# A change to a kernel

A Trainium2 kernel in raw Bass for eight cores. Each change is traced through the code before it is run; then its result is given, and at the end why.

## The inputs

From the reference program:

~~~python
kernel_name = 'mk_seq_postln_d1_jaxref_1024_450b25'
~~~

The reference program's inputs, by name, type and shape, before any split over the cores:

~~~text
L0_attn_input_tensor: float32 [8, 4096, 1024]
L0_attn_ln_gamma: float32 [1024]
L0_attn_ln_beta: float32 [1024]
L0_attn_W_in: float32 [1024, 4232]
L0_attn_b_in: float32 [4232]
L0_attn_A_log: float32 [8]
L0_attn_D_skip: float32 [8]
L0_attn_dt_bias: float32 [8]
L0_attn_W_out: float32 [2048, 1024]
L0_attn_b_out: float32 [1024]
L0_ffn_U1: float32 [1024, 256]
L0_ffn_V1: float32 [256, 4096]
L0_ffn_b1: float32 [4096]
L0_ffn_U2: float32 [4096, 256]
L0_ffn_V2: float32 [256, 1024]
L0_ffn_b2: float32 [1024]
~~~

## The kernel

This version passes the check below. Parts that the changes do not touch are left out, as marked.

~~~python
import numpy as np
from contextlib import ExitStack
import concourse.bass as bass
import concourse.mybir as mybir
from concourse.bass import AP
from concourse.bass_utils import run_bass_kernel_spmd
F32 = mybir.dt.float32
I32 = mybir.dt.int32
AF = mybir.ActivationFunctionType
ALU = mybir.AluOpType
D = 1024
SEQ = 4096
HEADS = 8
T = 512
NT = SEQ // T
NC = 4
EPS = 1e-5
RING = 6
WZ, WX, WO, WU2, WU1, WV1, WV2, WP = 0, 16, 32, 48, 56, 58, 66, 68
TZ, TX, TO = WZ, WX, WO
TP = 48
PAIR = {1: 4, 2: 5, 3: 3, 4: 0, 5: 1, 6: 6, 7: 2}
RAW = {1: 0, 2: 2, 6: 3}
COMB = {4: 0, 5: 1, 7: 2, 3: 3}
def build_nc():
    nc = bass.Bass("TRN2", target_bir_lowering=False)
    ctx = ExitStack()
    def din(name, shape):
        return nc.dram_tensor(name, shape, F32, kind="ExternalInput")
    dx = din("x", [SEQ, D])
    dxf = din("xf", [8, 128, SEQ])
    dw = din("wst", [84, 128, 1024])
# ... lines 33 to 50 left out
    dout = nc.dram_tensor("out", [SEQ, D], F32, kind="ExternalOutput")
    dscr = nc.dram_tensor("scr", [2, 8, T], F32, kind="Internal")
    dwt = nc.dram_tensor("wt", [64, 128, 1024], F32, kind="Internal")
    def sb(name, *shape):
        return ctx.enter_context(nc.sbuf_tensor(name, list(shape), F32))
    uT = [sb("uT0", 128, 8, T), sb("uT1", 128, 8, T)]
# ... lines 57 to 59 left out
    xs = [sb("xs0", 128, NC, 512), sb("xs1", 128, NC, 512)]
    M = [sb("M0", 128, 2, 2, 384), sb("M1", 128, 2, 2, 384)]
    W = sb("W", 128, 2, 384)
    abc = sb("abc", 128, 2, T)
    S = sb("S", 128, 4608)
    MV = [sb("MV0", 128, T), sb("MV1", 128, T)]
# ... lines 66 to 71 left out
    PT = sb("PT", 128, 2, T)
    Hs = sb("Hs", 128, 4, T)
    bxb = sb("bxb", 128, 2048)
    bob = sb("bob", 128, 1024)
    b2b = sb("b2b", 128, 1024)
# ... lines 77 to 102 left out
    wT = dtl
    su = [S[:, i * 1024:(i + 1) * 1024].rearrange("p (a b) -> p a b", a=4) for i in range(3)]
    sy = [S[:, 3072 + i * 512:3072 + (i + 1) * 512].rearrange("p (a b) -> p a b", a=2) for i in range(3)]
    hp = [S[:, 3072 + i * 768:3072 + (i + 1) * 768].rearrange("p (a b) -> p a b", a=3) for i in range(2)]
    tw = [S[:, i * 2048:(i + 1) * 2048].rearrange("p (a b) -> p a b", a=4) for i in range(2)]
    tw += [uT[1][:, i * 4:(i + 1) * 4, :] for i in range(2)]
    Wf = xst[1]
    Rb, Mb = xst[0][:, 0:512], xst[0][:, 512:1024]
    QT = PT
    PS = ctx.enter_context(nc.psum_tensor("PS", [128, 4096], F32))
    def ps(bank, n=512, off=0, p0=0, pn=128):
        return PS[p0:p0 + pn, bank * 512 + off:bank * 512 + off + n]
    def sem(name):
        return ctx.enter_context(nc.semaphore(name))
    pe_lnb, pe_dt, pe_bc, pe_z, pe_atm, pe_btm, pe_g = (
        sem(n) for n in ("pe_lnb", "pe_dt", "pe_bc", "pe_z", "pe_atm", "pe_btm", "pe_g"))
    pe_t, pe_p, pe_h, pe_q, pe_f, pe_xs, pe_y, pe_hinc, pe_o = (
        sem(n) for n in ("pe_t", "pe_p", "pe_h", "pe_q", "pe_f", "pe_xs", "pe_y", "pe_hinc", "pe_o"))
    pe_zp, pe_xp, pe_op = (sem(n) for n in ("pe_zp", "pe_xp", "pe_op"))
    v_u = sem("v_u")
    v_pro, v_st, v_dg, v_na, v_bc, v_a, v_stk, v_gb = (
        sem(n) for n in ("v_pro", "v_st", "v_dg", "v_na", "v_bc", "v_a", "v_stk", "v_gb"))
    v_x1T, v_e, v_mv, v_m, v_qt, v_xs, v_f, v_out, v_g, v_h, v_o, v_x1 = (
        sem(n) for n in ("v_x1T", "v_e", "v_mv", "v_m", "v_qt", "v_xs", "v_f", "v_out", "v_g", "v_h",
                         "v_o", "v_x1"))
    v_zc, v_xp, v_op, v_s3, v_sy, v_su, v_hp = (
        sem(n) for n in ("v_zc", "v_xp", "v_op", "v_s3", "v_sy", "v_su", "v_hp"))
    s_pro, s_l, s_w, s_z, s_e, s_mv, s_p, s_gelu, s_rm, s_uT, s_zc = (
        sem(n) for n in ("s_pro", "s_l", "s_w", "s_z", "s_e", "s_mv", "s_p", "s_gelu", "s_rm", "s_uT", "s_zc"))
    g_bw, g_b2, g_tw = (sem(n) for n in ("g_bw", "g_b2", "g_tw"))
    d_res, d_out, d_scr, d_r, d_xf, d_abc = (
        sem(n) for n in ("d_res", "d_out", "d_scr", "d_r", "d_xf", "d_abc"))
    d_xst = [sem("d_xst%d" % i) for i in range(2)]
    d_tl, d_ts = ([sem("%s%d" % (n, i)) for i in range(4)] for n in ("d_tl", "d_ts"))
    d_w = [sem("d_w%d" % i) for i in range(RING)]
    d_late, d_xf0 = sem("d_late"), sem("d_xf0")
    d_row = [sem("d_row%d" % i) for i in range(NC)]
    n_res, n_late = 12, 6
    d_ts_all = [16 * (6 + 4)] * 4
    def zbase(j, q):
        return 28 * (j - 1) + 7 * q
    def xbase(j, g):
        return 14 * (j - 1) + 7 * g
    def z_weights(j, q, ns):
        return [((dw, WZ + 4 * q + RAW[n]) if n in RAW else (dwt, TZ + 4 * q + COMB[n]), pe_zp, zbase(j, q) + n)
                for n in ns]
    def o_weights(j, q, ns):
        return [((dw, WO + 4 * q + RAW[n]) if n in RAW else (dwt, TO + 4 * q + COMB[n]), pe_op, zbase(j, q) + n)
                for n in ns]
    def x_weights(j, g, ns):
        out = []
        for n in ns:
            for h in range(2):
                if n in RAW:
                    place = (dw, WX + 8 * g + 4 * h + RAW[n])
                else:
                    place = (dwt, TX + 8 * g + 4 * h + COMB[n])
                out.append((place, pe_xp, xbase(j, g) + n))
        return out
    first, rest = (1, 2, 3, 4), (5, 6, 7)
    stream = []
    for q in range(4):
        stream += [((dw, WZ + 4 * q + 2 * kh + fh), pe_z, 4 * q + 2 * fh + 2) for fh in range(2) for kh in range(2)]
        stream += [((dw, WX + 8 * (q // 2) + 4 * h + 2 * kh + q % 2), pe_xs, 4 * q + 4)
               for kh in range(2) for h in range(2)]
        if q:
            stream += [((dw, WO + 4 * (q - 1) + i), pe_o, 4 * q) for i in range(4)]
    stream += [((dw, WO + 12 + i), pe_o, 16) for i in range(4)]
    n_first = len(stream)
    for j in range(1, NT + 1):
        if j < NT:
            stream += z_weights(j, 0, first + rest)
        stream += [((dw, WU1 + i), pe_p, 2 * j) for i in range(2)]
        for p in range(16):
            if p % 2 == 0:
                stream += [((dw, WV1 + p // 2), pe_h, 32 * (j - 1) + 2 * p + 4)]
            if p:
                stream += [((None, p - 1), pe_q, 16 * (j - 1) + p)]
        stream += [((None, 15), pe_q, 16 * j)]
        if j < NT:
            stream += x_weights(j, 0, (1,))
        stream += [((dw, WV2 + i), pe_f, 4 * j) for i in range(2)]
        if j < NT:
            stream += x_weights(j, 0, first[1:] + rest) + z_weights(j, 1, first + rest)
            stream += o_weights(j, 0, first + rest) + z_weights(j, 2, first + rest)
            stream += x_weights(j, 1, first + rest) + o_weights(j, 1, first + rest)
            stream += z_weights(j, 3, first + rest)
            stream += o_weights(j, 2, first + rest) + o_weights(j, 3, first + rest)
    landings, landed = [0] * RING, []
    for n, ((tensor, _), _, _) in enumerate(stream):
        landings[n % RING] += 16 if tensor else 32
        landed.append(landings[n % RING])
    def sync_program(e):
# ... lines 196 to 199 left out
        ):
            e.dma_start(out=dst, in_=src).then_inc(d_res, 16)
        for n, ((tensor, place), _, _) in enumerate(stream):
            if n == n_first:
                for i in range(4):
                    e.wait_ge(d_ts[i], d_ts_all[i])
            if n == RING:
                for dst, src in (
                    (mask[:], dmask.ap()), (Dbc[:], AP(ddsk, 0, [[0, 128], [1, 8]])),
                    (bxb[:], AP(dbx, 0, [[0, 128], [1, 2048]])), (bob[:], AP(dbo, 0, [[0, 128], [1, 1024]])),
                    (b2b[:], AP(db2, 0, [[0, 128], [1, 1024]])), (b1[:], db1.ap()),
                ):
                    e.dma_start(out=dst, in_=src).then_inc(d_late, 16)
            if n >= RING:
                _, done, count = stream[n - RING]
                e.wait_ge(done, count)
            if tensor is None:
                e.dma_start(out=ring[:, n % RING, 0:512],
                            in_=AP(dwt, (TP + place) * 131072, [[1024, 128], [1, 512]])).then_inc(d_w[n % RING], 16)
                e.dma_start(out=ring[:, n % RING, 512:896],
                            in_=AP(dw, (WP + place) * 131072, [[1024, 128], [1, 384]])).then_inc(d_w[n % RING], 16)
                continue
            e.dma_start(out=ring[:, n % RING], in_=AP(tensor, place * 131072, [[1024, 128], [1, 1024]])).then_inc(
                d_w[n % RING], 16)
        e.wait_ge(d_out, 16 * NC * NT)
    def tensor_program(e):
        taken = 0
        def slot():
            nonlocal taken
            n = taken
            taken += 1
            e.wait_ge(d_w[n % RING], landed[n])
            return ring[:, n % RING]
        def ln_broadcast(j):
            e.wait_ge(v_dg, j + 1)
            if j == 1:
                e.wait_ge(v_h, 3)
            elif j:
                e.wait_ge(v_f, 4 * (j - 1))
            e.matmul(ps(6), ones[:, 0:128], Wf[:, 0:512], start=True, stop=True)
            e.matmul(ps(7), ones[:, 0:128], Wf[:, 512:1024], start=True, stop=True).then_inc(pe_lnb, 1)
        def dt_and_bc(j):
            if j == 0:
                for k in range(8):
                    e.wait_ge(s_uT, k + 1)
                    dt = e.matmul(ps(6, p0=32 * (k % 4), pn=8), wdt[:, k, :], uT[0][:, k, :], start=(k < 4), stop=(k >= 4))
                    bc = e.matmul(ps(7), wbc[:, k, :], uT[0][:, k, :], start=(k == 0), stop=(k == 7))
                dt.then_inc(pe_dt, 1)
                bc.then_inc(pe_bc, 1)
                return
            e.wait_ge(s_uT, 8 * j + 8)
            e.wait_ge(v_h, 8 * j)
            for k in range(8):
                mm = e.matmul(ps(6, p0=32 * (k % 4), pn=8), wdt[:, k, :], uT[j % 2][:, k, :], start=(k < 4), stop=(k >= 4))
            mm.then_inc(pe_dt, 1)
            for k in range(8):
                mm = e.matmul(ps(7), wbc[:, k, :], uT[j % 2][:, k, :], start=(k == 0), stop=(k == 7))
            mm.then_inc(pe_bc, 1)
        def z_group(q):
            for i in range(4):
                n = 4 * q + i
                if i % 2 == 0:
                    w = [slot(), slot()]
                if i >= 2 or q == 1:
                    e.wait_ge(s_z, n - 1)
                elif q >= 2:
                    e.wait_ge(v_o, 4 * (q - 2) + 3)
                for k in range(8):
                    o = (k % 4) * 256 + (i % 2) * 128
                    mm = e.matmul(ps(i % 2), w[k // 4][:, o:o + 128], uT[0][:, k, :], start=(k == 0), stop=(k == 7))
                mm.then_inc(pe_z, 1)
        def operand(n, a, combined, k, half):
            if n in (1, 2):
                return a[:, k + half * (n - 1), 0:256]
            if n in (5, 7):
                return a[:, k + (half if n == 7 else 0), 256:512]
            return combined[{4: 0, 3: 1, 6: 2}[n]][:, k, :]
        def z_product(j, q, n):
            a, x = ((0, 2) if q == 3 else (2, 0))
            bank = a if n in (1, 3, 5, 7) else x
            sc, vc = 16 * (j - 1) + 4 * q, 12 * (j - 1) + 3 * q
            if n == 3 and q == 0:
                e.wait_ge(v_su, j)
            if n == 5 and q == 0:
                e.wait_ge(v_s3, j)
            if n >= 3:
                done, count = {3: (s_zc, sc + 1), 4: (v_zc, vc + 1), 5: (s_zc, sc + 2),
                               6: (s_zc, sc + 3), 7: (v_zc, vc + 2)}[n]
                e.wait_ge(done, count)
            elif q == 0 and j == 1:
                e.wait_ge(v_o, 16)
            elif q == 0:
                e.wait_ge(v_op, zbase(j, 0) - 2 + n)
            elif q == 1:
                e.wait_ge(v_xp, xbase(j, 0) + 5 + n)
            else:
                e.wait_ge(v_op, zbase(j, q - 2) + 5 + n)
            w = slot()
            for i in range(2):
                for k in range(4):
                    mm = e.matmul(ps(bank, 256, i * 256), w[:, k * 256 + i * 128:k * 256 + (i + 1) * 128],
                                  operand(n, uT[j % 2], su, k, 4), start=(n in (1, 2, 4) and i == 0 and k == 0),
                                  stop=(k == 3), skip_group_check=True)
            mm.then_inc(pe_zp, 1)
        def x_product(j, g, n):
            bank = 0 if n in (1, 3, 5, 7) else 2
            if n >= 3:
                e.wait_ge(v_xp, xbase(j, g) + n - 2)
            elif g and n == 1:
                e.wait_ge(v_zc, 12 * (j - 1) + 9)
            elif g:
                e.wait_ge(s_zc, 16 * (j - 1) + 12)
            w = [slot(), slot()]
            for i in range(2):
                for k in range(4):
                    mm = e.matmul(ps(bank + i), operand(n, uT[j % 2], su, k, 4)[:, i * 128:(i + 1) * 128],
                                  w[k // 2][:, (k % 2) * 512:(k % 2 + 1) * 512], start=(n in (1, 2, 4) and k == 0),
                                  stop=(k == 3), skip_group_check=True)
            mm.then_inc(pe_xp, 1)
        def o_product(j, q, n):
            a, x = ((0, 2) if q in (0, 3) else (2, 0))
# ... lines 321 to 338 left out
            for i in range(2):
                for k in range(2):
                    mm = e.matmul(ps(bank + i), operand(n, sz[q % 2], sy, k, 2)[:, i * 128:(i + 1) * 128],
                                  w[:, k * 512:(k + 1) * 512], start=(n in (1, 2, 4) and k == 0),
                                  stop=(k == 1), skip_group_check=True)
            mm.then_inc(pe_op, 1)
        def chain(j):
            e.wait_ge(v_bc, j + 1)
# ... lines 347 to 361 left out
        def ffn(j):
            x1T = uT[j % 2]
            e.wait_ge(v_x1, 4 * j + 4)
            for f in range(8):
                if f >= 4:
                    e.wait_ge(v_x1T, 8 * j + f - 3)
                elif f in (0, 2) and j + 1 < NT:
                    done, count = (v_zc, 12 * j + 3) if f == 0 else (s_zc, 16 * j + 4)
                    e.wait_ge(done, count)
                for c in range(NC):
                    mm = e.transpose(ps(f % 4, 128, c * 128), r[:, c, f * 128:(f + 1) * 128], ident[:])
                mm.then_inc(pe_t, 1)
            w = [slot(), slot()]
            if j + 1 < NT:
                e.wait_ge(v_gb, j + 2)
            for mt in range(2):
# ... lines 378 to 384 left out
            def hidden(m):
                if m % 4 == 0:
                    w1[m // 4] = slot()
                if m >= 4:
                    e.wait_ge(s_gelu, 32 * j + m - 3)
                for k in range(2):
                    o = (m % 4) * 256 + k * 128
                    mm = e.matmul(ps(m % 4), w1[m // 4][:, o:o + 128], PT[:, k, :], start=(k == 0), stop=(k == 1))
                mm.then_inc(pe_h, 1)
            def second(p):
                w = slot()
                e.wait_ge(v_hp, 16 * j + p + 1)
                for n in (1, 2, 7, 3, 4, 5, 6):
                    o = PAIR[n] * 128
                    mm = e.matmul(ps(4 + (n - 1) // 2, 256, (n - 1) % 2 * 256), w[:, o:o + 128],
                                  operand(n, Hs[:, 2 * (p % 2):2 * (p % 2) + 2], hp[p % 2], 0, 1)
                                  if n in (1, 2, 5, 7) else hp[p % 2][:, {4: 0, 3: 1, 6: 2}[n], :],
                                  start=(p == 0 and n in (1, 3, 5, 7)), stop=(p == 15), skip_group_check=True)
                mm.then_inc(pe_q, 1)
            hidden(0)
            hidden(1)
            for p in range(1, 16):
                hidden(2 * p)
                hidden(2 * p + 1)
                second(p - 1)
            second(15)
        def ffn_out(j):
            w = [slot(), slot()]
            e.wait_ge(v_qt, j + 1)
            for c in range(NC):
                if c >= 2:
                    e.wait_ge(v_f, 4 * j + c - 1)
                for n2 in range(2):
                    for k2 in range(2):
                        mm = e.matmul(ps(4 + 2 * (c % 2) + n2), QT[:, k2, c * 128:(c + 1) * 128],
                                      w[k2][:, n2 * 512:(n2 + 1) * 512], start=(k2 == 0), stop=(k2 == 1))
                mm.then_inc(pe_f, 1)
        def x_group(q):
            w = [slot(), slot(), slot(), slot()]
            for c in range(NC):
                n = 4 * q + c
                if c >= 2 or q == 1:
                    e.wait_ge(v_xs, n - 1)
                elif q >= 2:
                    e.wait_ge(v_o, 4 * (q - 2) + 4)
                for k in range(8):
                    mm = e.matmul(ps(2 + c % 2), uT[0][:, k, c * 128:(c + 1) * 128],
                                  w[k // 2][:, (k % 2) * 512:(k % 2 + 1) * 512], start=(k == 0), stop=(k == 7))
                mm.then_inc(pe_xs, 1)
        def ssm(j, q, b):
            n = 8 * j + 2 * q + b
            X, m, ts = xs[q % 2], M[q % 2], slice(b * 256, (b + 1) * 256)
            if j:
                e.wait_ge(v_xp, xbase(j, q // 2) + ((2, 7) if q % 2 == 0 else (6, 5))[b])
            else:
                e.wait_ge(v_xs, 4 * q + 2 * b + 2)
            e.wait_ge(v_m, n + 1)
            if n % 8:
                e.wait_ge(v_g, n)
            elif j:
                e.wait_ge(v_f, 4 * j)
            else:
                e.wait_ge(v_gb, 1)
            for hh in range(2):
                for pt in range(2):
                    pc = slice(hh * 256 + pt * 128, hh * 256 + (pt + 1) * 128)
                    e.matmul(ps(4 + hh, 256, pt * 256), X[:, 2 * b, pc], m[:, b, hh, 0:256],
                             start=(pt == 0), stop=False, skip_group_check=True)
                    e.matmul(ps(4 + hh, 128, pt * 256 + 128), X[:, 2 * b + 1, pc], m[:, b, hh, 256:384],
                             start=False, stop=False, skip_group_check=True)
            e.wait_ge(v_mv, 4 * j + q + 1)
            if n:
                e.wait_ge(v_h, n)
            for pt in range(2):
                for hh in range(2):
                    hp = slice(hh * 64, (hh + 1) * 64)
                    mm = e.matmul(ps(4 + hh, 256, pt * 256), hS[hp, q, pt * 128:(pt + 1) * 128], MV[q % 2][hp, ts],
                                  start=False, stop=True, skip_group_check=True)
            mm.then_inc(pe_y, 1)
            e.wait_ge(g_bw, 4 * j + q + 1)
            if j + 1 < NT and (q, b) == ((0, 0) if j else (1, 1)):
                e.wait_ge(s_rm, j + 2)
            for s in range(2):
                for hh in range(2):
                    mm = e.matmul(ps(6, 256, 0, hh * 64, 64), Bw[q % 2][:, 2 * b + s, hh, :],
                                  X[:, 2 * b + s, hh * 256:(hh + 1) * 256], start=(s == 0), stop=(s == 1))
            mm.then_inc(pe_hinc, 1)
        def o_group(q):
            w = [slot(), slot(), slot(), slot()]
            for c in range(NC):
                n = 4 * q + c
                e.wait_ge(v_g, 2 * q + c // 2 + 1)
                if c >= 2 or q == 3:
                    e.wait_ge(v_o, n - 1)
                elif c == 0:
                    e.wait_ge(s_z, 4 * (q + 1) + 4)
                else:
                    e.wait_ge(v_xs, 4 * (q + 1) + 4)
                for n2 in range(2):
                    for kk in range(4):
                        o = (kk % 2) * 512
                        mm = e.matmul(ps(2 * (c % 2) + n2), sz[q % 2][:, kk, c * 128:(c + 1) * 128],
                                      w[kk // 2 * 2 + n2][:, o:o + 512], start=(kk == 0), stop=(kk == 3))
                mm.then_inc(pe_o, 1)
        e.wait_ge(d_res, 16 * n_res)
        ln_broadcast(0)
        dt_and_bc(0)
        z_group(0)
        chain(0)
        x_group(0)
        z_group(1)
        ssm(0, 0, 0)
        x_group(1)
        ssm(0, 0, 1)
        o_group(0)
        z_group(2)
        ssm(0, 1, 0)
        x_group(2)
        ln_broadcast(1)
        ssm(0, 1, 1)
        o_group(1)
        z_group(3)
        ssm(0, 2, 0)
        x_group(3)
        ssm(0, 2, 1)
        ssm(0, 3, 0)
        o_group(2)
        ssm(0, 3, 1)
        o_group(3)
        for j in range(1, NT):
            dt_and_bc(j)
            for n in first + rest:
                z_product(j, 0, n)
            chain(j)
            ffn(j - 1)
            x_product(j, 0, 1)
            ffn_out(j - 1)
            x_product(j, 0, 2)
            x_product(j, 0, 3)
            if j + 1 < NT:
                ln_broadcast(j + 1)
            for n in first[3:] + rest:
                x_product(j, 0, n)
# ... lines 528 to 557 left out
            for n in first + rest:
                o_product(j, 3, n)
        ffn(NT - 1)
        ffn_out(NT - 1)
    def vector_program(e):
        e.memset(hS[:], 0.0)
# ... lines 564 to 578 left out
        def ln_rows(c, done):
            e.drain()
            for i in range(2):
                for h in range(2):
                    e.bn_stats(bst[:, c + i, h, :], r[:, c + i, h * 512:(h + 1) * 512])
            e.drain()
            for i in range(2):
                e.bn_aggr(mv[:, c + i, :], bst[:, c + i, :, :].rearrange("p a b -> p (a b)"))
            rsqrt(slice(c, c + 2))
            for i in range(c, c + 2):
                e.tensor_scalar(r[:, i, :], r[:, i, :], mv[:, i, 0:1], rs[:, i:i + 1],
                                ALU.subtract, ALU.mult).then_inc(done, 1)
        def row_stats(j, c):
            if j:
                e.wait_ge(d_xst[c % 2], 16 * (2 * (j - 1) + c // 2 + 1))
                rows = xst[c % 2][:]
            else:
                e.wait_ge(d_row[c], 16)
                rows = r[:, c, :]
            for i in range(2):
                st = e.bn_stats(bst[:, c, i, :], rows[:, i * 512:(i + 1) * 512])
            if j:
                st.then_inc(v_st, 1)
        def row_scales(j):
            e.drain()
            for c in range(NC):
                e.bn_aggr(mv[:, c, :], bst[:, c, :, :].rearrange("p a b -> p (a b)"))
            rsqrt(slice(0, NC))
            e.scalar_tensor_tensor(nm[:], mv[:, :, 0], -1.0, rs[:], ALU.mult, ALU.mult)
            e.drain()
        def row_diagonals(j):
            if j == 0:
                e.wait_ge(d_res, 16 * n_res)
            e.drain()
            for c in range(NC):
                e.tensor_scalar_mul(Wf[:, c * 128:(c + 1) * 128], ident[:], rs[:, c:c + 1])
            for c in range(NC):
                dg = e.tensor_scalar_mul(Wf[:, 512 + c * 128:512 + (c + 1) * 128], ident[:], nm[:, c:c + 1])
            dg.then_inc(v_dg, 1)
        def ln1(j):
            for c in range(NC):
                row_stats(j, c)
            row_scales(j)
            row_diagonals(j)
# ... lines 623 to 654 left out
        def columns(j):
# ... lines 656 to 666 left out
            e.drain().then_inc(v_gb, 1)
        def differences(j, q):
            n = 4 * j + q
            m = M[q % 2]
            e.wait_ge(d_abc, 16 * (n + 1))
            if n >= 2:
                e.wait_ge(pe_y, 2 * n - 2)
            for b in range(2):
                for hh in range(2):
                    h, t0 = 2 * q + hh, b * 256
                    e.tensor_scalar(m[:, b, hh, 0:256], abc[:, hh, t0:t0 + 256],
                                    atm[:, 2 * b, 32 + h:33 + h], 0.0, ALU.subtract, ALU.min)
                    dif = e.tensor_scalar(m[:, b, hh, 256:384], abc[:, hh, t0 + 128:t0 + 256],
                                          atm[:, 2 * b + 1, 32 + h:33 + h], 0.0, ALU.subtract, ALU.min)
            dif.then_inc(v_e, 1)
        def masks(j, q, b):
            n = 4 * j + q
            m = M[q % 2]
            e.drain()
            for hh in range(2):
                h = 2 * q + hh
                e.tensor_scalar_mul(W[:, hh, 0:256], Gm[:, b, 0:256], atm[:, 2 * b, h:h + 1])
                e.tensor_scalar_mul(W[:, hh, 256:384], Gm[:, b, 256:384], atm[:, 2 * b + 1, h:h + 1])
            e.drain()
            if b == 0:
                e.wait_ge(s_e, n + 1)
            e.tensor_tensor(m[:, b], m[:, b], W[:], ALU.mult)
            e.drain()
            for hh in range(2):
                h = 2 * q + hh
                for o in (0, 256):
                    dd = e.scalar_tensor_tensor(m[:, b, hh, o:o + 128], ident[:], Dbc[:, h:h + 1],
                                                m[:, b, hh, o:o + 128], ALU.mult, ALU.add)
            dd.then_inc(v_m, 1)
        def carries(j, q):
            e.wait_ge(s_mv, 4 * j + q + 1)
            e.tensor_copy(el[q % 2][:], MV[q % 2][:, 255:512:256])
            e.drain()
            e.tensor_tensor(MV[q % 2][:], MV[q % 2][:], C2[:], ALU.mult).then_inc(v_mv, 1)
        def all_masks(j, q):
            differences(j, q)
            carries(j, q)
            masks(j, q, 0)
            masks(j, q, 1)
        def xs_out(j, q, c):
            n = 16 * j + 4 * q + c
            e.wait_ge(pe_xs, n + 1)
            if c == 0 and 4 * j + q >= 2:
                e.wait_ge(pe_hinc, 2 * (4 * j + q) - 2)
            e.tensor_tensor(xs[q % 2][:, c, :], ps(2 + c % 2), bxb[:, q * 512:(q + 1) * 512],
                            ALU.add).then_inc(v_xs, 1)
        def gate(j, q, b):
            n = 8 * j + 2 * q + b
            ts = slice(b * 256, (b + 1) * 256)
            e.wait_ge(pe_y, n + 1)
            e.wait_ge(s_z, 16 * j + 4 * q + 4)
            e.tensor_tensor(sz[q % 2][:, :, ts], PS[:, 2048:3072].rearrange("p (a b) -> p a b", a=4),
                            sz[q % 2][:, :, ts], ALU.mult).then_inc(v_g, 1)
            e.wait_ge(pe_hinc, n + 1)
            e.scalar_tensor_tensor(hS[:, q, :], hS[:, q, :], el[q % 2][:, b:b + 1], ps(6, 256),
                                   ALU.mult, ALU.add).then_inc(v_h, 1)
        def z_add(j, q, n):
            z = sz[q % 2]
            e.wait_ge(pe_zp, zbase(j, q) + n)
            e.wait_ge(s_zc, 16 * (j - 1) + 4 * q + {2: 1, 5: 3, 6: 2}[n])
            a, x = ((0, 2) if q == 3 else (2, 0))
            p = ps(a if n == 5 else x).rearrange("p (a b) -> p a b", a=2)
            dst = {2: z[:, 0:2, 0:256], 5: z[:, 2:4, 256:512], 6: z[:, 2:4, 0:256]}[n]
            e.tensor_tensor(dst, p, dst, ALU.add).then_inc(v_zc, 1)
        def x_sum(j, g, n):
            e.wait_ge(pe_xp, xbase(j, g) + n)
            bank = 0 if n in (1, 3, 5, 7) else 2
            p = PS[:, bank * 512:(bank + 2) * 512].rearrange("p (a b) -> p a b", a=2)
            fh, c = {1: (0, 0), 2: (0, 0), 3: (1, 0), 4: (1, 2), 5: (1, 2), 6: (1, 0), 7: (0, 2)}[n]
            dst = xs[fh][:, c:c + 2, :]
            if n in (1, 3, 4, 7):
                bias = bxb[:, (2 * g + fh) * 512:(2 * g + fh + 1) * 512]
                for i in range(2):
                    ev = e.tensor_tensor(dst[:, i, :], p[:, i, :], bias, ALU.add)
# ... lines 746 to 749 left out
        def o_sum(j, q, n):
            e.wait_ge(pe_op, zbase(j, q) + n)
            a, x = ((0, 2) if q in (0, 3) else (2, 0))
            bank = a if n in (1, 3, 5, 7) else x
            p = PS[:, bank * 512:(bank + 2) * 512].rearrange("p (a b) -> p a b", a=2)
            c = 2 if n in (4, 5, 7) else 0
            d = 0 if n in (1, 2, 7) else 512
            dst = r[:, c:c + 2, d:d + 512]
            e.drain()
            e.tensor_tensor(dst, p, dst, ALU.add).then_inc(v_op, 1)
        def y_parts(j, q):
            z = sz[q % 2]
            a11, a12, a21, a22 = z[:, 0:2, 0:256], z[:, 2:4, 0:256], z[:, 0:2, 256:512], z[:, 2:4, 256:512]
            if 4 * (j - 1) + q:
                e.wait_ge(pe_op, zbase(j, q) - 1)
            e.drain()
            e.tensor_tensor(sy[0], a21, a22, ALU.add)
            e.drain()
            e.tensor_tensor(sy[1], sy[0], a11, ALU.subtract)
            e.tensor_tensor(a21, a11, a21, ALU.subtract)
            e.drain()
            e.tensor_tensor(sy[2], a12, sy[1], ALU.subtract).then_inc(v_sy, 1)
        def scaled(j, i):
            u = uT[j % 2][:, 2 * i:2 * i + 2, :]
            e.tensor_tensor(u, u, Rb.unsqueeze(1).broadcast_to([128, 2, 512]), ALU.mult)
            e.drain()
            e.tensor_tensor(u, u, Mb.unsqueeze(1).broadcast_to([128, 2, 512]), ALU.add).then_inc(v_u, 1)
        def u_part(j, i):
            u = uT[j % 2]
            if i == 0:
# ... lines 780 to 783 left out
                else:
                    e.wait_ge(pe_zp, zbase(j, 0))
                e.tensor_tensor(su[0], u[:, 0:4, 256:512], u[:, 4:8, 256:512], ALU.add)
            elif i == 1:
# ... lines 788 to 792 left out
        def residual(j):
            if j:
                e.wait_ge(d_r, 16 * j)
            for c in range(NC):
                e.scalar_tensor_tensor(r[:, c, :], r[:, c, :], 2.0, bob[:], ALU.mult, ALU.add)
            e.drain()
        def o_out(j, q, c):
            e.wait_ge(pe_o, 16 * j + 4 * q + c + 1)
            e.tensor_tensor(r[:, c, :], PS[:, 2 * (c % 2) * 512:2 * (c % 2) * 512 + 1024], r[:, c, :],
                            ALU.add).then_inc(v_o, 1)
        def ffn_sum(j, c):
            e.wait_ge(pe_f, 4 * j + c + 1)
            e.wait_ge(g_b2, 4 * j + c + 1)
            b0 = 2048 + 1024 * (c % 2)
            e.drain()
            e.tensor_tensor(r[:, c, :], PS[:, b0:b0 + 1024], r[:, c, :], ALU.add).then_inc(v_f, 1)
        def x1_copies(j):
            for f in range(8):
                e.wait_ge(pe_t, 8 * j + f + 1)
                e.tensor_copy(uT[j % 2][:, f, :], ps(f % 4)).then_inc(v_x1T, 1)
        def hidden_parts(j, p):
            h, o = Hs[:, 2 * (p % 2):2 * (p % 2) + 2], hp[p % 2]
            a11, a12, a21, a22 = h[:, 0, 0:256], h[:, 1, 0:256], h[:, 0, 256:512], h[:, 1, 256:512]
            e.wait_ge(s_gelu, 32 * j + 2 * p + 2)
            if 16 * j + p >= 2:
                e.wait_ge(pe_q, 16 * j + p - 1)
            e.tensor_tensor(o[:, 0], a21, a22, ALU.add)
            e.drain()
            e.tensor_tensor(o[:, 1], o[:, 0], a11, ALU.subtract)
            e.tensor_tensor(a21, a11, a21, ALU.subtract)
            e.drain()
            e.tensor_tensor(o[:, 2], a12, o[:, 1], ALU.subtract).then_inc(v_hp, 1)
        def q_copies(j):
            e.wait_ge(pe_q, 16 * (j + 1))
            def p(n):
                return ps(4 + (n - 1) // 2, 256, (n - 1) % 2 * 256)
# ... lines 829 to 837 left out
            e.tensor_tensor(q12, p(4), q12, ALU.add)
            e.drain()
            e.tensor_tensor(q22, p(4), q22, ALU.add)
            e.tensor_tensor(q12, p(6), q12, ALU.add)
            e.drain().then_inc(v_qt, 1)
        ln1(0)
        e.tensor_add(bdt[:], bdt[:], dtb[:])
        e.wait_ge(s_pro, 1)
        e.tensor_scalar_mul(Acol[:], Acol[:], -1.0)
        e.wait_ge(s_rm, 1)
        e.wait_ge(d_xf0, 16)
        for i in range(4):
            scaled(0, i)
        steps(0)
        columns(0)
        all_masks(0, 0)
        for c in range(NC):
            xs_out(0, 0, c)
        gate(0, 0, 0)
        all_masks(0, 1)
        for c in range(NC):
            xs_out(0, 1, c)
        gate(0, 0, 1)
        residual(0)
        for c in range(NC):
            o_out(0, 0, c)
        ln1(1)
        gate(0, 1, 0)
        all_masks(0, 2)
        for c in range(NC):
            xs_out(0, 2, c)
        gate(0, 1, 1)
        e.drain()
        for c in range(NC):
            o_out(0, 1, c)
        gate(0, 2, 0)
        all_masks(0, 3)
        e.wait_ge(s_rm, 2)
        e.wait_ge(d_xf, 16)
        for c in range(NC):
            xs_out(0, 3, c)
            scaled(1, c)
        gate(0, 2, 1)
        gate(0, 3, 0)
        e.drain()
        for c in range(NC):
            o_out(0, 2, c)
        gate(0, 3, 1)
        for i in range(3):
            u_part(1, i)
        e.drain()
        for c in range(NC):
            o_out(0, 3, c)
            if c == 1:
                ln_rows(0, v_x1)
        for j in range(1, NT):
            steps(j)
            ln_rows(2, v_x1)
            z_add(j, 0, 5)
            z_add(j, 0, 6)
            columns(j)
            x1_copies(j - 1)
            differences(j, 0)
            hidden_parts(j - 1, 0)
            carries(j, 0)
            hidden_parts(j - 1, 1)
            masks(j, 0, 0)
            hidden_parts(j - 1, 2)
            masks(j, 0, 1)
            hidden_parts(j - 1, 3)
            differences(j, 1)
            for i in range(4):
                hidden_parts(j - 1, 4 + i)
                if j + 1 < NT:
                    row_stats(j + 1, i)
            hidden_parts(j - 1, 8)
            if j + 1 < NT:
                row_scales(j + 1)
            hidden_parts(j - 1, 9)
            if j + 1 < NT:
                row_diagonals(j + 1)
            for p in range(10, 16):
                hidden_parts(j - 1, p)
# ... lines 921 to 930 left out
            x_sum(j, 0, 4)
            carries(j, 1)
            masks(j, 1, 0)
            x_sum(j, 0, 5)
            masks(j, 1, 1)
            x_sum(j, 0, 6)
            if j + 1 < NT:
                e.wait_ge(s_rm, j + 2)
                e.wait_ge(d_xf, 16 * (j + 1))
# ... lines 940 to 1013 left out
    def scalar_program(e):
        def ln_copies(j):
            e.wait_ge(pe_lnb, j + 1)
            e.activation(Rb, ps(6), AF.Identity)
            e.activation(Mb, ps(7), AF.Identity).then_inc(s_rm, 1)
        def affine(j):
            for f in range(8):
                e.wait_ge(v_u, 4 * j + f // 2 + 1)
                e.activation(uT[j % 2][:, f, :], uT[j % 2][:, f, :], AF.Identity, scale=gam[:, f:f + 1],
                             bias=bet[:, f:f + 1]).then_inc(s_uT, 1)
        def silu(q):
            for i in range(4):
                ft = 4 * q + i
                e.wait_ge(pe_z, ft + 1)
                e.activation(sz[q % 2][:, i, :], ps(i % 2), AF.Silu, bias=bz[:, ft:ft + 1]).then_inc(s_z, 1)
        def z_put(j, q, n):
            z = sz[q % 2]
            e.wait_ge(pe_zp, zbase(j, q) + n)
            a, x = ((0, 2) if q == 3 else (2, 0))
            p = ps(x if n == 4 else a).rearrange("p (a b) -> p a b", a=2)
            dst = {1: z[:, 0:2, 0:256], 3: z[:, 2:4, 0:256], 4: z[:, 2:4, 256:512], 7: z[:, 0:2, 256:512]}[n]
            e.activation(dst, p, AF.Identity).then_inc(s_zc, 1)
        def z_silu(j, q):
            e.wait_ge(v_zc, 12 * (j - 1) + 3 * q + 3)
            e.drain()
            for i in range(4):
                ft = 4 * q + i
                z = sz[q % 2][:, i, :]
                e.activation(z, z, AF.Silu, bias=bz[:, ft:ft + 1]).then_inc(s_z, 1)
        def exps(j, q):
            n = 4 * j + q
            e.wait_ge(d_abc, 16 * (n + 1))
            if n >= 2:
                e.wait_ge(pe_y, 2 * n - 2)
            for hh in range(2):
                hp = slice(hh * 64, (hh + 1) * 64)
                mvx = e.activation(MV[q % 2][hp, :], abc[hp, hh, :], AF.Exp)
            mvx.then_inc(s_mv, 1)
            e.wait_ge(v_e, n + 1)
            mf = M[q % 2][:].rearrange("p a b c -> p (a b c)")
            e.activation(mf, mf, AF.Exp).then_inc(s_e, 1)
        def softplus(j):
            e.wait_ge(v_na, j + 1)
            e.activation(dtl, dtn, AF.Exp)
            e.drain()
            e.activation(dtl, dtl, AF.Ln, bias=ones[64:72, 0:1]).then_inc(s_l, 1)
        def step_weights(j):
            e.wait_ge(v_a, j + 1)
            for b in range(2):
                bs = slice(b * 256, (b + 1) * 256)
                wx = e.activation(wT[:, bs], aT[:, bs], AF.Exp, scale=-1.0, bias=aT[:, b * 256 + 255:b * 256 + 256])
            wx.then_inc(s_w, 1)
        def hidden(j):
            for mt in range(2):
                e.wait_ge(pe_p, 2 * j + mt + 1)
                e.activation(PT[:, mt, :], ps(4 + mt), AF.Identity).then_inc(s_p, 1)
            for m in range(32):
                n = 32 * j + m
                e.wait_ge(pe_h, n + 1)
                if n >= 4:
                    e.wait_ge(pe_q, n // 2 - 1)
                e.activation(Hs[:, m % 4], ps(m % 4), AF.Gelu_apprx_tanh, bias=b1[:, m:m + 1]).then_inc(s_gelu, 1)
        e.dma_start(out=uT[0][:], in_=AP(dxf, 0, [[SEQ, 128], [128 * SEQ, 8], [1, T]])).then_inc(d_xf0, 16)
        e.wait_ge(d_res, 16 * n_res)
        e.activation(Acol[:], Acol[:], AF.Exp).then_inc(s_pro, 1)
        ln_copies(0)
        affine(0)
        softplus(0)
        step_weights(0)
        silu(0)
        exps(0, 0)
        silu(1)
        exps(0, 1)
        silu(2)
        exps(0, 2)
        ln_copies(1)
        silu(3)
        exps(0, 3)
        affine(1)
        for j in range(1, NT):
            softplus(j)
            z_put(j, 0, 1)
            step_weights(j)
            for n in (3, 4, 7):
                z_put(j, 0, n)
            z_silu(j, 0)
            exps(j, 0)
            hidden(j - 1)
            exps(j, 1)
            if j + 1 < NT:
                ln_copies(j + 1)
            for n in (1, 3, 4, 7):
                z_put(j, 1, n)
            z_silu(j, 1)
            for n in (1, 3, 4, 7):
                z_put(j, 2, n)
            z_silu(j, 2)
            if j + 1 < NT:
                affine(j + 1)
            exps(j, 2)
            exps(j, 3)
            for n in (1, 3, 4, 7):
                z_put(j, 3, n)
            z_silu(j, 3)
        hidden(NT - 1)
    def gpsimd_program(e):
        def load_rows(j, c):
            if c < 2:
                if j > 1:
                    e.wait_ge(v_st, 4 * (j - 2) + c + 3)
                e.wait_ge(v_u, 4 * j)
                e.wait_ge(pe_lnb, j)
            elif c >= 2:
                e.wait_ge(v_st, 4 * (j - 1) + c - 1)
            e.dma_start(out=xst[c % 2][:], in_=AP(dx, (j * T + c * 128) * D, [[D, 128], [1, D]])).then_inc(
                d_xst[c % 2], 16)
        def load_features(j):
            if j >= 2:
                e.wait_ge(pe_p, 2 * (j - 1))
            else:
                for i in range(2, 4):
                    e.wait_ge(d_ts[i], d_ts_all[i])
            e.dma_start(out=uT[j % 2][:], in_=AP(dxf, j * T, [[SEQ, 128], [128 * SEQ, 8], [1, T]])).then_inc(d_xf, 16)
        def spread(j, q):
            n = 4 * j + q
            if n:
                e.wait_ge(v_e, n)
                e.wait_ge(s_mv, n)
            e.dma_start(out=abc[:], in_=AP(dscr, (j % 2) * 8 * T + 2 * q * T, [[0, 128], [T, 2], [1, T]])).then_inc(
                d_abc, 16)
        def weighted_b(j, q):
            n = 4 * j + q
            if q == 0:
                e.wait_ge(v_gb, j + 1)
            if n >= 2:
                e.wait_ge(pe_hinc, 2 * n - 2)
            for c in range(NC):
                for hh in range(2):
                    h = 64 + 2 * q + hh
                    bw = e.tensor_scalar(Bw[q % 2][:, c, hh, :], Btm[:, c, :], atm[:, c, h:h + 1], None, ALU.mult)
            bw.then_inc(g_bw, 1)
        def parts(i):
            place = 4 * (i // 2) * 131072 + i % 2 * 512
            raw = AP(dw, place, [[1024, 128], [131072, 4], [1, 512]])
            if i < 24:
                return raw, [AP(dwt, place, [[1024, 128], [131072, 4], [1, 512]])]
            return raw, [AP(dwt, (TP + 4 * (i - 24)) * 131072 + c * 128, [[1024, 128], [131072, 4], [1, 128]])
                         for c in range(4)]
        def load_part(i):
            if i >= 4:
                e.wait_ge(d_ts[i % 4], 16 * (i // 4))
            e.dma_start(out=tw[i % 4], in_=parts(i)[0]).then_inc(d_tl[i % 4], 16)
        def combine(i):
            t = tw[i % 4]
            if i + 2 < 28:
                load_part(i + 2)
            e.wait_ge(d_tl[i % 4], 16 * (i // 4 + 1))
            e.tensor_tensor(t[:, 0], t[:, 1], t[:, 0], ALU.subtract)
            e.tensor_tensor(t[:, 1], t[:, 3], t[:, 1], ALU.subtract).then_inc(g_tw, 1)
            e.wait_ge(g_tw, 3 * i + 1)
            e.tensor_tensor(t[:, 3], t[:, 3], t[:, 0], ALU.subtract).then_inc(g_tw, 1)
            e.wait_ge(g_tw, 3 * i + 2)
            e.tensor_tensor(t[:, 2], t[:, 2], t[:, 3], ALU.subtract).then_inc(g_tw, 1)
            e.wait_ge(g_tw, 3 * i + 3)
            stores = parts(i)[1]
            for c, out in enumerate(stores):
                src = t if len(stores) == 1 else t[:, c].rearrange("p (a b) -> p a b", a=4)
                e.dma_start(out=out, in_=src).then_inc(d_ts[i % 4], 16)
        def spread_first(j):
            e.wait_ge(v_a, j + 1)
            e.dma_start(out=dscr.ap()[j % 2], in_=aT[:]).then_inc(d_scr, 16)
            e.wait_ge(d_scr, 16 * (j + 1))
            spread(j, 0)
        def store(j):
            for c in range(NC):
                e.wait_ge(v_out, 4 * j + c + 1)
                e.dma_start(out=AP(dout, (j * T + c * 128) * D, [[D, 128], [1, D]]), in_=r[:, c, :]).then_inc(d_out, 16)
        def load_residual(j):
            e.wait_ge(d_out, 16 * NC * j)
            e.dma_start(out=r[:], in_=AP(dx, j * T * D, [[D, 128], [128 * D, NC], [1, D]])).then_inc(d_r, 16)
        def add_b2(j):
            e.wait_ge(pe_t, 8 * (j + 1))
            for c in range(NC):
                e.tensor_tensor(r[:, c, :], r[:, c, :], b2b[:], ALU.add).then_inc(g_b2, 1)
        for c in range(NC):
            e.dma_start(out=r[:, c, :], in_=AP(dx, c * 128 * D, [[D, 128], [1, D]])).then_inc(d_row[c], 16)
        load_part(0)
        load_part(1)
        spread_first(0)
        weighted_b(0, 0)
        spread(0, 1)
        load_rows(1, 0)
        load_rows(1, 1)
        weighted_b(0, 1)
        for i in range(0, 12):
            combine(i)
        spread(0, 2)
        for i in range(12, 18):
            combine(i)
        load_rows(1, 2)
        load_rows(1, 3)
        weighted_b(0, 2)
        for i in range(18, 28):
            combine(i)
        load_features(1)
        spread(0, 3)
        weighted_b(0, 3)
        for j in range(1, NT):
            spread_first(j)
            weighted_b(j, 0)
            spread(j, 1)
            add_b2(j - 1)
            if j + 1 < NT:
                load_features(j + 1)
                for c in range(NC):
                    load_rows(j + 1, c)
            weighted_b(j, 1)
            spread(j, 2)
            store(j - 1)
            load_residual(j)
            weighted_b(j, 2)
            spread(j, 3)
            weighted_b(j, 3)
        add_b2(NT - 1)
        store(NT - 1)
    with nc.Block("mamba_ffn", no_gpsimd_drain=True) as B:
        B.tensor(tensor_program)
# ... lines 1241 to 1246 left out
def _prep_shared(L0_attn_W_in, L0_attn_b_in, L0_attn_A_log, L0_attn_D_skip,
# ... lines 1248 to 1261 left out
    wp = np.zeros((16, 128, 1024), np.float32)
    for i, (kh, fh) in enumerate(((0, 0), (1, 0), (1, 1))):
        wp[:, :, i * 128:(i + 1) * 128] = up[:, kh, :, fh, :]
    v2 = f(L0_ffn_V2).reshape(2, 128, 1024)
    m["wst"] = c(np.concatenate([wz, wx, wo, u2, u1, v1, v2, wp], axis=0))
# ... lines 1267 to 1307 left out
~~~

## The check

Each version is built for the chip and then run in the instruction-level simulator with its race detector on. The run must end, and the outputs must be finite and agree with the reference within bounds. A version can fail by a data race, a semaphore race, a deadlock, NaN or inf, wrong values, a read of memory that it has not written, or a refusal by the build. The simulator fills memory that was never written with NaN and refuses most reads of bytes that still belong to an earlier tile.

## Change 1, to the kernel above

~~~diff
--- before.py
+++ after.py
@@ -118,7 +118,7 @@
         sem(n) for n in ("pe_lnb", "pe_dt", "pe_bc", "pe_z", "pe_atm", "pe_btm", "pe_g"))
     pe_t, pe_p, pe_h, pe_q, pe_f, pe_xs, pe_y, pe_hinc, pe_o = (
         sem(n) for n in ("pe_t", "pe_p", "pe_h", "pe_q", "pe_f", "pe_xs", "pe_y", "pe_hinc", "pe_o"))
-    pe_zp, pe_xp, pe_op = (sem(n) for n in ("pe_zp", "pe_xp", "pe_op"))
+    pe_zp, pe_xp, pe_op, pe_xw = (sem(n) for n in ("pe_zp", "pe_xp", "pe_op", "pe_xw"))
     v_u = sem("v_u")
     v_pro, v_st, v_dg, v_na, v_bc, v_a, v_stk, v_gb = (
         sem(n) for n in ("v_pro", "v_st", "v_dg", "v_na", "v_bc", "v_a", "v_stk", "v_gb"))
@@ -163,8 +163,9 @@
     stream = []
     for q in range(4):
         stream += [((dw, WZ + 4 * q + 2 * kh + fh), pe_z, 4 * q + 2 * fh + 2) for fh in range(2) for kh in range(2)]
-        stream += [((dw, WX + 8 * (q // 2) + 4 * h + 2 * kh + q % 2), pe_xs, 4 * q + 4)
-               for kh in range(2) for h in range(2)]
+        for i in range(4):
+            place = (dw, WX + 8 * (q // 2) + 4 * (i % 2) + 2 * (i // 2) + q % 2)
+            stream += [(place, pe_xw, 3 * q + i + 1) if i < 3 else (place, pe_xs, 4 * q + 4)]
         if q:
             stream += [((dw, WO + 4 * (q - 1) + i), pe_o, 4 * q) for i in range(4)]
     stream += [((dw, WO + 12 + i), pe_o, 16) for i in range(4)]
@@ -233,7 +234,7 @@
         def ln_broadcast(j):
             e.wait_ge(v_dg, j + 1)
             if j == 1:
-                e.wait_ge(v_h, 3)
+                e.wait_ge(v_h, 5)
             elif j:
                 e.wait_ge(v_f, 4 * (j - 1))
             e.matmul(ps(6), ones[:, 0:128], Wf[:, 0:512], start=True, stop=True)
@@ -260,8 +261,10 @@
                 n = 4 * q + i
                 if i % 2 == 0:
                     w = [slot(), slot()]
-                if i >= 2 or q == 1:
+                if i >= 2:
                     e.wait_ge(s_z, n - 1)
+                elif q == 1:
+                    e.wait_ge(v_xs, i + 1)
                 elif q >= 2:
                     e.wait_ge(v_o, 4 * (q - 2) + 3)
                 for k in range(8):
@@ -420,17 +423,22 @@
                                       w[k2][:, n2 * 512:(n2 + 1) * 512], start=(k2 == 0), stop=(k2 == 1))
                 mm.then_inc(pe_f, 1)
         def x_group(q):
-            w = [slot(), slot(), slot(), slot()]
-            for c in range(NC):
-                n = 4 * q + c
-                if c >= 2 or q == 1:
-                    e.wait_ge(v_xs, n - 1)
-                elif q >= 2:
-                    e.wait_ge(v_o, 4 * (q - 2) + 4)
-                for k in range(8):
-                    mm = e.matmul(ps(2 + c % 2), uT[0][:, k, c * 128:(c + 1) * 128],
-                                  w[k // 2][:, (k % 2) * 512:(k % 2 + 1) * 512], start=(k == 0), stop=(k == 7))
-                mm.then_inc(pe_xs, 1)
+            for k in range(8):
+                if k % 2 == 0:
+                    w = slot()
+                for c in range(NC):
+                    if k == 0 and c < 2:
+                        e.wait_ge(s_z, 4 * q + 3 + c)
+                    elif k == 0 and c == 2 and q == 1:
+                        e.wait_ge(v_xs, 4)
+                    elif k == 0 and c == 2 and q >= 2:
+                        e.wait_ge(v_o, 4 * (q - 2) + 4)
+                    mm = e.matmul(ps(c), uT[0][:, k, c * 128:(c + 1) * 128], w[:, k % 2 * 512:(k % 2 + 1) * 512],
+                                  start=(k == 0), stop=(k == 7))
+                    if k % 2 == 1 and c == NC - 1 and k < 7:
+                        mm.then_inc(pe_xw, 1)
+                    if k == 7:
+                        mm.then_inc(pe_xs, 1)
         def ssm(j, q, b):
             n = 8 * j + 2 * q + b
             X, m, ts = xs[q % 2], M[q % 2], slice(b * 256, (b + 1) * 256)
@@ -462,7 +470,7 @@
                                   start=False, stop=True, skip_group_check=True)
             mm.then_inc(pe_y, 1)
             e.wait_ge(g_bw, 4 * j + q + 1)
-            if j + 1 < NT and (q, b) == ((0, 0) if j else (1, 1)):
+            if j + 1 < NT and (q, b) == ((0, 0) if j else (2, 1)):
                 e.wait_ge(s_rm, j + 2)
             for s in range(2):
                 for hh in range(2):
@@ -477,7 +485,7 @@
                 if c >= 2 or q == 3:
                     e.wait_ge(v_o, n - 1)
                 elif c == 0:
-                    e.wait_ge(s_z, 4 * (q + 1) + 4)
+                    e.wait_ge(v_xs, 4 * (q + 1) + 2)
                 else:
                     e.wait_ge(v_xs, 4 * (q + 1) + 4)
                 for n2 in range(2):
@@ -500,12 +508,12 @@
         z_group(2)
         ssm(0, 1, 0)
         x_group(2)
-        ln_broadcast(1)
         ssm(0, 1, 1)
         o_group(1)
         z_group(3)
         ssm(0, 2, 0)
         x_group(3)
+        ln_broadcast(1)
         ssm(0, 2, 1)
         ssm(0, 3, 0)
         o_group(2)
@@ -713,7 +721,7 @@
             e.wait_ge(pe_xs, n + 1)
             if c == 0 and 4 * j + q >= 2:
                 e.wait_ge(pe_hinc, 2 * (4 * j + q) - 2)
-            e.tensor_tensor(xs[q % 2][:, c, :], ps(2 + c % 2), bxb[:, q * 512:(q + 1) * 512],
+            e.tensor_tensor(xs[q % 2][:, c, :], ps(c), bxb[:, q * 512:(q + 1) * 512],
                             ALU.add).then_inc(v_xs, 1)
         def gate(j, q, b):
             n = 8 * j + 2 * q + b
@@ -853,32 +861,45 @@
         all_masks(0, 0)
         for c in range(NC):
             xs_out(0, 0, c)
+        all_masks(0, 1)
         gate(0, 0, 0)
-        all_masks(0, 1)
         for c in range(NC):
             xs_out(0, 1, c)
         gate(0, 0, 1)
         residual(0)
-        for c in range(NC):
-            o_out(0, 0, c)
-        ln1(1)
+        o_out(0, 0, 0)
+        differences(0, 2)
+        o_out(0, 0, 1)
+        carries(0, 2)
+        masks(0, 2, 0)
+        o_out(0, 0, 2)
+        masks(0, 2, 1)
+        o_out(0, 0, 3)
         gate(0, 1, 0)
-        all_masks(0, 2)
         for c in range(NC):
             xs_out(0, 2, c)
         gate(0, 1, 1)
         e.drain()
+        o_out(0, 1, 0)
+        differences(0, 3)
+        o_out(0, 1, 1)
+        carries(0, 3)
+        masks(0, 3, 0)
+        o_out(0, 1, 2)
+        masks(0, 3, 1)
+        o_out(0, 1, 3)
+        ln1(1)
+        gate(0, 2, 0)
         for c in range(NC):
-            o_out(0, 1, c)
-        gate(0, 2, 0)
-        all_masks(0, 3)
+            xs_out(0, 3, c)
+        gate(0, 2, 1)
         e.wait_ge(s_rm, 2)
         e.wait_ge(d_xf, 16)
-        for c in range(NC):
-            xs_out(0, 3, c)
-            scaled(1, c)
-        gate(0, 2, 1)
+        scaled(1, 0)
+        scaled(1, 1)
         gate(0, 3, 0)
+        scaled(1, 2)
+        scaled(1, 3)
         e.drain()
         for c in range(NC):
             o_out(0, 2, c)
@@ -1082,13 +1103,13 @@
         step_weights(0)
         silu(0)
         exps(0, 0)
+        exps(0, 1)
         silu(1)
-        exps(0, 1)
+        exps(0, 2)
         silu(2)
-        exps(0, 2)
+        exps(0, 3)
+        silu(3)
         ln_copies(1)
-        silu(3)
-        exps(0, 3)
         affine(1)
         for j in range(1, NT):
             softplus(j)
@@ -1212,11 +1233,11 @@
             combine(i)
         load_rows(1, 2)
         load_rows(1, 3)
+        spread(0, 3)
         weighted_b(0, 2)
         for i in range(18, 28):
             combine(i)
         load_features(1)
-        spread(0, 3)
         weighted_b(0, 3)
         for j in range(1, NT):
             spread_first(j)
~~~

### Trace

1. The hunks, in order.
   - Semaphores: adds `pe_xw`.
   - Stream: x weights release on `pe_xw` 3q+i+1 for i<3, and on `pe_xs` 4q+4 for i=3.
   - `ln_broadcast(1)`: waits `v_h` 5 instead of 3, banks 6 and 7.
   - `z_group(1)`: i<2 waits `v_xs` i+1 instead of `s_z`, banks 0 and 1.
   - `x_group`: k outermost, one slot per two k, banks 0 to 3 (one per c).
   - `ssm`: the `s_rm` 2 wait moves from (1,1) to (2,1).
   - `o_group`: c=0 waits `v_xs` 4(q+1)+2.
   - Tensor order: `ln_broadcast(1)` goes after `x_group(3)`.
   - `xs_out`: reads `ps(c)`.
   - Vector order: masks move earlier, `ln1(1)` goes after the fourth `o_out(0, 1, ...)`, and `scaled(1, ...)` moves.
   - Scalar order: `exps(0, 1..3)` move before `silu(1..3)`, and `ln_copies(1)` after `silu(3)`.
   - GpSimd order: `spread(0, 3)` moves up behind `load_rows(1, 3)`.

2. Stream and `pe_xw`. The old order was kh outer, h inner, with place 4h+2kh. The new one has h=i%2 and kh=i//2, which is the same sequence, and the old `w[k // 2]` equals the slot now taken at even k.
   - Increments come at k=1, 3, 5 with c=3: counts 1, 2, 3 for q=0; 4, 5, 6 for q=1; 10, 11, 12 for q=3. The last slot is released by `pe_xs` 4, 8, 16.
   - Each increment rides on the last matmul that reads its slot. The Trainium skill's TensorE page states that matmuls start and complete in program order, so all earlier readers of the slot are finished too.
   - Slots are consumed as z, x, z, x, o and so on, matching the stream. Neither a reuse race nor a ring cycle appears.

3. Does `x_group` overwrite unread PSUM?
   - Bank 0 waits `s_z` 4q+3, which is the silu of z tile i=2. Bank 1 waits 4q+4, the tile i=3. For q=0 these are 3 and 4; for q=3, 15 and 16.
   - Banks 2 and 3: for q=1, `v_xs` 4 covers all of `xs_out(0, 0, ...)`. For q=2 and 3, `v_o` 4 and 8 cover every `o_out` of group q-2.
   - For q=0 nothing is awaited on banks 2 and 3. What `chain` writes is partly left out, so its banks are not judged.
   - The four accumulations open at once are in four different banks, so each `start=(k == 0)` clears bits only in its own bank, as the Trainium skill's PSUM page describes.

4. Do the other bank waits follow?
   - `z_group(1)`: i=0 and 1 wait `v_xs` 1 and 2, the readers of banks 0 and 1.
   - `z_group(2)`: `v_o` 3 means c=0 and c=2 of `o_out(0, 0, ...)` have been read; those hold banks 0 and 1.
   - `o_group(0)`: c=0 waits `v_xs` 6 (banks 0 and 1 of x group 1), c=1 waits 8 (banks 2 and 3). `o_group(2)` waits 14 and 16. q=3 uses `v_o` 11 and 12.
   - `xs_out` reads bank c after `pe_xs` n+1, where n's last matmul is k=7 on that c. Every bank hand-over here is ordered by a semaphore.

5. Early scalar and vector order. Can `exps(0, 1)` before `silu(1)` stall?
   - It needs `d_abc` 32 from `spread(0, 1)`, which needs `v_e` 1 and `s_mv` 1, both from group 0.
   - It also needs `v_e` 2 from `differences(0, 1)`, which follows `xs_out(0, 0, ...)`; that needs only `x_group(0)` and `silu(0)`. It proceeds.
   - `differences(0, 2)` follows `o_out(0, 0, 0)` and needs `d_abc` 48 and `pe_y` 2. `spread(0, 2)` needs `v_e` 2 and `s_mv` 2 and stands behind `combine(11)` on GpSimd, which depends only on its own DMAs. It proceeds, giving `v_e` 3.

6. The GpSimd sequence after `combine(17)` is now `load_rows(1, 2)`, `load_rows(1, 3)`, `spread(0, 3)`, `weighted_b(0, 2)`. What does `load_rows(1, 2)` await?
   - The line is `e.wait_ge(v_st, 4 * (j - 1) + c - 1)`. With j=1 and c=2 it is `v_st` >= 1; with c=3, `v_st` >= 2.
   - `v_st` is raised in `row_stats` by `if j: st.then_inc(v_st, 1)`. Its first raise is `row_stats(1, 0)`, called from `ln1(1)`.
   - In the old vector order `ln1(1)` stood right after `o_out(0, 0, 3)`, before `all_masks(0, 2)`. It has since been moved down.

7. The new vector order around it: `gate(0, 1, 1)`, drain, `o_out(0, 1, 0)`, `differences(0, 3)`, `o_out(0, 1, 1)`, `carries(0, 3)`, the two masks with the remaining `o_out`, then `ln1(1)`.
   - `differences(0, 3)` has n=3 and executes `e.wait_ge(d_abc, 16 * (n + 1))`, which is 64.
   - Each `spread` adds 16. The ones before are (0,0), (0,1) and (0,2), so `d_abc` stands at 48. The fourth addition is `spread(0, 3)`.
   - `spread(0, 3)` is issued by GpSimd only after its wait `v_st` >= 1 in `load_rows(1, 2)` has passed.

8. Is there another way out of this circle?
   - Vector waits for `d_abc` 64, which needs `spread(0, 3)`. GpSimd stands in front of it on `v_st` 1, which needs `row_stats(1, 0)`, behind vector's wait. Both are sequential programs on one engine, and wait instructions hold what follows.
   - The printed lines give `v_st` no other raiser. The left-out helpers have not been seen to raise it, and its thresholds match exactly four raises per chunk from `row_stats`.
   - `d_abc` is raised only in `spread`.
   - In the old order `ln1(1)` came early and `spread(0, 3)` late, so the same wait was met. The two moves together make the cycle.

9. Does execution get that far? `o_out(0, 1, 0)` needs `pe_o` 5. `o_group(1)` c=0 needs `v_g` 3 and `v_xs` 10. `gate(0, 1, 0)` needs `g_bw` 2, from `weighted_b(0, 1)`, which precedes combine on GpSimd. `x_group(2)` needs `v_o` 4, and masks (0,1) are done. Vector therefore arrives at `differences(0, 3)` and stops. Scalar stops at `exps(0, 3)` on the same `d_abc` 64; tensor follows when `z_group(3)` wants `v_o` 7 or later.

10. Remaining places, briefly. `ln_broadcast(1)` at `v_h` 5 needs `gate(0, 2, 0)`, which follows `ln1(1)` and is never reached. The later `s_rm` and `scaled` moves lie past the stop too. Before the stop, `el[0]` is rewritten for group 2 only after `gate(0, 0, 1)` and the drain in `residual(0)`, and `MV[0]` only after `pe_y` 2, so no earlier race shows.

11. Weighing. The bank and ring changes are ordered. The cycle `d_abc` 64 / `v_st` 1 between vector and GpSimd holds on every schedule and is met in the first chunk. The forecast is a deadlock.

Verdict before the run: it deadlocks (chance of passing: 3 in 100).

### Result

The version deadlocked.

~~~text
DeadlockException: Deadlock detected!
simulate(): machine quiescent with 5 timeline(s) still parked — deadlock:
  Core 0: PL waits for DVE, DVE waits for PL.
  Core 0: PL is stuck at I-19388 (EventSemaphore, just before kernel.py:1149): v_st (Sem122) is 0 and must be >= 1. DVE I-9596 (BNStats, kernel.py:607) would add 1, but comes 47 instructions after I-9549, where DVE is stuck; 27 more instructions would add to it.
  Core 0: DVE is stuck at I-9549 (EventSemaphore, just before kernel.py:685): d_abc (Sem167) is 48 and must be >= 64. PL I-19394 (DMACopy, kernel.py:1163) would add 16, but comes 6 instructions after I-19388, where PL is stuck; 28 more instructions would add to it.
  Core 0: ACT is stuck at I-15732 (EventSemaphore, just before kernel.py:1071): d_abc (Sem167) is 48 and must be >= 64. PL I-19394 (DMACopy, kernel.py:1163) would add 16, but comes 6 instructions after I-19388, where PL is stuck; 28 more instructions would add to it.
  Core 0: PE is stuck at I-487 (EventSemaphore, just before kernel.py:494): v_o (Sem139) is 5 and must be >= 6. DVE I-9560 (TensorTensor, kernel.py:809) would add 1, but comes 11 instructions after I-9549, where DVE is stuck; 10 more instructions would add to it.
  Core 0: SP is stuck at I-17366 (EventSemaphore, just before kernel.py:223): pe_o (Sem115) is 7 and must be >= 8. PE I-495 (Matmult, kernel.py:494) would add 1, but comes 8 instructions after I-487, where PE is stuck; 8 more instructions would add to it.
~~~

## Trying a fix

Steps 7 and 8 found it: DVE holds at d_abc 48 of 64, while PL holds at v_st 0 of 1 in `load_rows(1, 2)`, before `spread(0, 3)`. The repair issues that spread before both row loads; its own waits, v_e 3 and s_mv 3, come earlier.

~~~diff
--- before.py
+++ after.py
@@ -1232,7 +1232,7 @@
         for i in range(12, 18):
             combine(i)
+        spread(0, 3)
         load_rows(1, 2)
         load_rows(1, 3)
-        spread(0, 3)
         weighted_b(0, 2)
         for i in range(18, 28):
~~~

`differences(0, 2)` and `exps(0, 2)` release the spread, so d_abc reaches 64 and vector reaches `ln1(1)`, which raises v_st for both row loads. Nothing before `ln1(1)` needs `weighted_b(0, 2)`, and v_h 5 follows it. No count changes. The new risk is a fault past the old stop, in the moved `ln_broadcast(1)` and `scaled(1, ...)` or in left-out aliases; the printed waits there appear ordered, so a pass is likely. Chance of passing: 86 in 100.

The patched version passed the check.

The run passes, so the circle is open and the check found nothing fatal past the old stop; the patched version was not run on a chip. The patch cures the fault and drops no wait. It also adds an order: `load_rows(1, 2)` and `load_rows(1, 3)` now also queue behind the spread's waits on `v_e` and `s_mv`. Running `ln1(1)` ahead of `differences(0, 3)` is another place to mend, not run here.

## Why change 1 failed

The rule comes from the code: each engine's program holds at its wait. Before the change `spread(0, 3)` also followed `load_rows(1, 2)`; what protected it was that `ln1(1)` ran before `all_masks(0, 3)`. The moved vector order alone takes that away. A chip would hang as well; the Trainium skill's hang-debugging page lists unsatisfiable semaphore waits as a kernel-level cause.

The trace in hindsight. Steps 6 and 7 and the circle in step 8 decided it; the message shows the same waits and values.

Step 8, "The two moves together make the cycle": false. `spread(0, 3)` stood behind `load_rows(1, 2)` before the change too; the vector reordering alone, which puts `ln1(1)` behind `differences(0, 3)`, makes the cycle.

Step 9, "tensor follows when `z_group(3)` wants `v_o` 7 or later": false. `o_group(1)` at c=3 wants `v_o` 6, and the message shows PE there with 5.

Step 5, "depends only on its own DMAs": `combine` also waits on `g_tw`, raised by its own instructions.

Step 3 left `chain` open. The deadlock does not settle it, but the patched version keeps `chain` and `x_group` unchanged and passes, so the check found no fault there. Step 8's doubt about unseen raisers of `v_st` is settled for this stop: the value was 0.

To carry over. When a block that raises a semaphore is moved later on one engine, or other work is moved ahead of it, list every wait on that semaphore and whatever is queued behind each wait, then check that nothing now ahead of the block needs one of those queued instructions.
